# A change to a kernel

A Trainium2 kernel in raw Bass. Each change is traced through the code before it is run; then its result is given, and at the end why.

## The inputs

From the reference program:

~~~python
kernel_name = 'mk_dlrm_tower_d1_rec_r8_d1d704'
~~~

The reference program's inputs, by name, type and shape:

~~~text
dense_ctx: float32 [1024, 16]
ids: int32 [1024, 39]
tbl_0: float32 [1250, 16]
tbl_1: float32 [12500, 16]
tbl_2: float32 [1250, 16]
tbl_3: float32 [12500, 16]
tbl_4: float32 [12500, 16]
tbl_5: float32 [12500, 16]
tbl_6: float32 [125000, 16]
tbl_7: float32 [1000, 16]
tbl_8: float32 [1250, 16]
tbl_9: float32 [12500, 16]
tbl_10: float32 [1000, 16]
tbl_11: float32 [1000, 16]
tbl_12: float32 [125000, 16]
tbl_13: float32 [1250, 16]
tbl_14: float32 [12500, 16]
tbl_15: float32 [125000, 16]
tbl_16: float32 [12500, 16]
tbl_17: float32 [1250, 16]
tbl_18: float32 [12500, 16]
tbl_19: float32 [1000, 16]
tbl_20: float32 [12500, 16]
tbl_21: float32 [1250, 16]
tbl_22: float32 [125000, 16]
tbl_23: float32 [1000, 16]
tbl_24: float32 [1250, 16]
tbl_25: float32 [125000, 16]
tbl_26: float32 [1250, 16]
tbl_27: float32 [12500, 16]
tbl_28: float32 [12500, 16]
tbl_29: float32 [125000, 16]
tbl_30: float32 [12500, 16]
tbl_31: float32 [12500, 16]
tbl_32: float32 [12500, 16]
tbl_33: float32 [1000, 16]
tbl_34: float32 [1250, 16]
tbl_35: float32 [1000, 16]
tbl_36: float32 [1250, 16]
tbl_37: float32 [1250, 16]
tbl_38: float32 [12500, 16]
W_top1: float32 [272, 512]
b_top1: float32 [512]
W_top2: float32 [512, 256]
b_top2: float32 [256]
W_top3: float32 [256, 1]
L0_rec_W1: float32 [128, 39, 39]
L0_rec_b1: float32 [128]
L0_rec_W2: float32 [128, 128, 39]
L0_rec_b2: float32 [128]
~~~

## The kernel

This version passes the check below.

~~~python
from contextlib import ExitStack
import numpy as np
import concourse.bass as bass
from concourse import mybir
from concourse.alu_op_type import AluOpType as ALU
ACT = mybir.ActivationFunctionType
F32 = mybir.dt.float32
F32R = mybir.dt.float32r
I32 = mybir.dt.int32
P = 128
B, M, D = 1024, 39, 16
S = 128
CTX = 16
F1, F2 = 512, 256
BLOCKS = B // P
QUARTERS = 4
DT = D // QUARTERS
N = DT * P
TILES = BLOCKS * QUARTERS
PAIRS = 2 * TILES
SHIFTS = (M + 1) // 2
SC = 3
K1 = SC * M
C1 = -(-SHIFTS // SC)
LAST_ROWS = (SHIFTS - SC * (C1 - 1)) * M
MB = 4
MA = 12
MD = M - MA
D_BANKS = -(-MD // MB)
A_BANKS = -(-MA // MB)
ORDER = "DDADDADDAD"
EARLY = 1
SLOTS = len(ORDER)
TILE_SLOTS = 2 * SLOTS
RING = 3
assert ORDER.count("D") == D_BANKS and ORDER.count("A") == A_BANKS
BK_ACC1, BK_T = 6, 7
STT_PER_PAIR = 2 * MD + 2
ACT_PER_PAIR = 2 * MA
ADDS_PER_PAIR = A_BANKS + 3
LOOKUPS_FIRST = 22
LOOKUPS_PER_PAIR = 5
GROUPS = ((0, 512), (512, 896), (896, 1024))
def fields(kind, j):
    if kind == "D":
        return range(MB * j, min(MB * j + MB, MD))
    return range(MD + MB * j, min(MD + MB * j + MB, M))
def bank_order():
    slots = [[("A", 0, a) for a in range(A_BANKS)] + [("A", 1, a) for a in range(EARLY)]]
    for p in range(PAIRS):
        d = a = 0
        for kind in ORDER:
            if kind == "D":
                slots.append([("D", p, d)])
                d += 1
            else:
                ahead, bank = divmod(EARLY + a, A_BANKS)
                slots.append([("A", p + 1 + ahead, bank)] if p + 1 + ahead < PAIRS else [])
                a += 1
    return slots
BANK_SLOTS = bank_order()
BANKS = [bank for banks in BANK_SLOTS for bank in banks]
NTH = {bank: n for n, bank in enumerate(BANKS)}
def stt_count(p, j):
    return p * STT_PER_PAIR + 2 * sum(len(fields("D", k)) for k in range(j + 1)) + 2 * (j == D_BANKS - 1)
def act_count(p, j):
    return p * ACT_PER_PAIR + 2 * sum(len(fields("A", k)) for k in range(j + 1))
def layer1_step(p, s):
    slot = SLOTS * p + s
    if slot <= C1:
        return 1, slot
    t, k = divmod(slot - 9, TILE_SLOTS)
    t += 2
    return (t, k // 2) if t < TILES and k % 2 == 0 and k // 2 <= C1 and slot >= 9 else None
def turn_step(p, s):
    t = p // 2 + 2
    return t if p % 2 == 0 and s == 4 and t < TILES else None
def block_step(p, s):
    return p // 8 - 1 if p % 8 == 0 and p and s == 6 else None
MLP_AT = {}
for g, tile in ((0, 17), (1, 29)):
    for c, s in enumerate((0, 6, 10, 14)):
        MLP_AT[TILE_SLOTS * tile + s] = (g, 1, c)
    for c, s in enumerate((0, 6)):
        MLP_AT[TILE_SLOTS * (tile + 1) + s] = (g, 2, c)
    MLP_AT[TILE_SLOTS * (tile + 1) + 10] = (g, 3, 0)
def mlp_step(p, s):
    return MLP_AT.get(SLOTS * p + s)
def staging_uses():
    uses = [("turn", 0), ("turn", 1), ("expand", 0, C1 - 1)]
    for p in range(PAIRS):
        for s in range(SLOTS):
            if (step := layer1_step(p, s)) and step[1] < C1:
                uses.append(("expand", *step))
            if (t := turn_step(p, s)) is not None:
                uses.append(("turn", t))
            if (i := block_step(p, s)) is not None:
                uses.append(("sums", i))
            if step := mlp_step(p, s):
                uses.append(("mlp", *step))
    uses.append(("sums", BLOCKS - 1))
    return {use: n for n, use in enumerate(uses)}
STAGED = staging_uses()
STAGING = list(STAGED)
MLP_STEPS = [use[1:] for use in STAGING if use[0] == "mlp"]
def cin_tower(nc, tables, ids, w1a, w1b, fold, w2, b2, sel, ident, wt1, wt1c, bt1, wt2, bt2, wt3, ctx_t, out):
    with ExitStack() as stack:
        def sb(name, shape, dt=F32):
            return stack.enter_context(nc.sbuf_tensor(name, shape, dt))
        def sem(name):
            return stack.enter_context(nc.semaphore(name))
        ps = stack.enter_context(nc.psum_tensor("ps", [P, 8, N], F32))
        ids_sb = sb("ids_sb", [P, BLOCKS, M], I32)
        e = sb("e", [P, BLOCKS, M * D])
        e_hl = sb("e_hl", [P, 2 * M, D])
        x0t = sb("x0t", [2 * M, 2, N], F32R)
        sel_st = sb("sel_st", [2 * M, C1, K1])
        sel_r = sb("sel_r", [2 * M, C1, K1], F32R)
        ident_sb = sb("ident_sb", [P, P])
        w1_sb = sb("w1_sb", [K1, C1, S])
        w1b_sb = sb("w1b_sb", [K1, C1, S])
        fold_sb = sb("fold_sb", [K1, C1, M])
        b2_sb = sb("b2_sb", [P, S])
        w2_st = sb("w2_st", [P, M * S])
        w2h = sb("w2h", [P, M * S], F32R)
        w2l = sb("w2l", [P, M * S], F32R)
        z1 = sb("z1", [P, 2, N])
        z1_last = sb("z1_last", [P, N])
        x1 = sb("x1", [S, 2, N])
        x1h = sb("x1h", [S, 2, N], F32R)
        x1l = sb("x1l", [S, 2, N], F32R)
        fy = sb("fy", [P, 2, 2, MA, S])
        fsum = sb("fsum", [P, 2, 2, S])
        acc = sb("acc", [P, 2, S])
        p2 = sb("p2", [P, 2, S])
        p2s = sb("p2s", [P, S])
        xs = sb("xs", [S, 2 * P])
        xt = sb("xt", [S, P])
        p1 = sb("p1", [S, B])
        p2t = sb("p2t", [S, B])
        bt1_sb = sb("bt1_sb", [P, F1 // P])
        bt2_sb = sb("bt2_sb", [P, F2 // P])
        wt1_sb = sb("wt1_sb", [P, 2, F1])
        wt1c_sb = sb("wt1c_sb", [CTX, F1])
        wt2_sb = sb("wt2_sb", [P, F1 // P, F2])
        wt3_sb = sb("wt3_sb", [P, F2 // P])
        ctx_sb = sb("ctx_sb", [CTX, B])
        hid1 = sb("hid1", [P, F1 // P, N])
        hid2 = sb("hid2", [P, F2 // P, N])
        y_sb = sb("y_sb", [1, B])
        s_ids = sem("s_ids")
        s_ids_all = sem("s_ids_all")
        s_sel = sem("s_sel")
        s_w1 = sem("s_w1")
        s_w2 = sem("s_w2")
        s_const = sem("s_const")
        s_mlpw = sem("s_mlpw")
        s_look = [sem(f"s_look{i}") for i in range(BLOCKS)]
        s_eh = sem("s_eh")
        s_el = sem("s_el")
        s_selr = sem("s_selr")
        s_w2h = sem("s_w2h")
        s_w2l = sem("s_w2l")
        s_w1sum = sem("s_w1sum")
        s_fold = sem("s_fold")
        s_w1ok = sem("s_w1ok")
        s_full = sem("s_full")
        s_x0t = sem("s_x0t")
        s_rep0 = sem("s_rep0")
        s_ones = sem("s_ones")
        s_z1 = sem("s_z1")
        s_mm1 = sem("s_mm1")
        s_x1h = sem("s_x1h")
        s_x1 = sem("s_x1")
        s_x1l = sem("s_x1l")
        s_y = sem("s_y")
        s_stt = sem("s_stt")
        s_fy = sem("s_fy")
        s_fsum = sem("s_fsum")
        s_p1 = sem("s_p1")
        s_p2s = sem("s_p2s")
        s_p2t = sem("s_p2t")
        s_hid = sem("s_hid")
        s_tail_mm = sem("s_tail_mm")
        s_tail = sem("s_tail")
        s_out = sem("s_out")
        constants = ((ident_sb[:], ident), (b2_sb[:], b2))
        mlp_weights = ((wt1_sb[:], wt1), (wt1c_sb[:], wt1c), (wt2_sb[:], wt2), (wt3_sb[:], wt3), (bt1_sb[:], bt1),
                       (bt2_sb[:], bt2), (ctx_sb[:], ctx_t))
        def emb(p, sub, m):
            d = DT * ((p // 2) % QUARTERS) + 2 * (p % 2) + sub
            return e[:, p // 8, m * D + d:m * D + d + 1]
        def y_bank(n, sub, width):
            return ps[:, 2 * (n % RING) + sub, 0:width]
        def drained(n):
            kind, p, j = BANKS[n]
            return (s_stt, stt_count(p, j)) if kind == "D" else (s_fy, act_count(p, j))
        def z1_of(t, v):
            return z1_last if v == C1 - 1 else z1[:, v % 2, :]
        def p1_ops(t):
            return 3 * t - -(-t // QUARTERS)
        with nc.Block() as block:
            @block.sync
            def _(sp):
                sp.dma_start(ids_sb[:, 0, :], ids[0:P, :]).then_inc(s_ids, 16)
                sp.dma_start(sel_st[:], sel).then_inc(s_sel, 16)
                sp.dma_start(ids_sb[:, 1:BLOCKS, :],
                             ids[P:B, :].rearrange("(t p) m -> p t m", p=P)).then_inc(s_ids_all, 16)
                for dst, src in ((w1_sb[:], w1a), (w1b_sb[:], w1b), (fold_sb[:], fold)):
                    sp.dma_start(dst, src).then_inc(s_w1, 16)
                for dst, src in constants:
                    sp.dma_start(dst, src).then_inc(s_const, 16)
                sp.dma_start(w2_st[:], w2).then_inc(s_w2, 16)
                for dst, src in mlp_weights:
                    sp.dma_start(dst, src).then_inc(s_mlpw, 16)
                sp.wait_ge(s_tail, 7)
                sp.dma_start(out, y_sb[:]).then_inc(s_out, 16)
                sp.wait_ge(s_out, 16)
            @block.gpsimd
            def _(pool):
                def look_up(n):
                    i, m = divmod(n, M)
                    nc.gpsimd.indirect_dma_start(
                        e[:, i, m * D:(m + 1) * D], None, tables[m], bass.IndirectOffsetOnAxis(ids_sb[:, i, m:m + 1], 0)
                    ).then_inc(s_look[i], 16)
                def added(p, k, j, out, a, b):
                    pool.wait_ge(s_fy, act_count(p, j))
                    if k:
                        pool.wait_ge(s_fsum, ADDS_PER_PAIR * p + k)
                    nc.gpsimd.tensor_tensor(out, a, b, ALU.add).then_inc(s_fsum, 1)
                def first_fields(p):
                    f = fy[:, p % 2, :, 0, :]
                    added(p, 0, 0, f, f, b2_sb[:].rearrange("p (o s) -> p o s", o=1).to_broadcast([P, 2, S]))
                def more_fields(p, j):
                    f, more = fy[:, p % 2, :, 0:4, :], fy[:, p % 2, :, MB * j:MB * (j + 1), :]
                    added(p, j, j, f, f, more)
                    if j == A_BANKS - 2:
                        added(p, j + 1, j, fy[:, p % 2, :, 0:2, :], fy[:, p % 2, :, 0:2, :], fy[:, p % 2, :, 2:4, :])
                def last_fields(p):
                    h, j = p % 2, A_BANKS - 1
                    last = MB * j
                    added(p, j + 1, j, fy[:, h, :, last:last + 2, :], fy[:, h, :, last:last + 2, :],
                          fy[:, h, :, last + 2:last + 4, :])
                    added(p, j + 2, j, fy[:, h, :, 0:2, :], fy[:, h, :, 0:2, :], fy[:, h, :, last:last + 2, :])
                    if p >= 2:
                        pool.wait_ge(s_stt, stt_count(p - 2, 0))
                    added(p, j + 3, j, fsum[:, h, :, :], fy[:, h, :, 0, :], fy[:, h, :, 1, :])
                def position_sum(t):
                    i, q = divmod(t, QUARTERS)
                    n, mine = p1_ops(t), p1[:, i * P:(i + 1) * P]
                    pool.wait_ge(s_x1, t + 1)
                    if t:
                        pool.wait_ge(s_p1, n)
                    nc.gpsimd.tensor_tensor(xs[:], x1[:, t % 2, 0:2 * P], x1[:, t % 2, 2 * P:4 * P],
                                            ALU.add).then_inc(s_p1, 1)
                    pool.wait_ge(s_p1, n + 1)
                    nc.gpsimd.tensor_tensor(xt[:] if q else mine, xs[:, 0:P], xs[:, P:2 * P], ALU.add).then_inc(s_p1, 1)
                    if q:
                        pool.wait_ge(s_p1, n + 2)
                        nc.gpsimd.tensor_tensor(mine, mine, xt[:], ALU.add).then_inc(s_p1, 1)
                pool.wait_ge(s_ids, 16)
                for n in range(M):
                    look_up(n)
                pool.wait_ge(s_ids_all, 16)
                for n in range(M, M + LOOKUPS_FIRST):
                    look_up(n)
                pool.wait_ge(s_const, 16 * len(constants))
                first_fields(0)
                for j in range(1, A_BANKS - 1):
                    more_fields(0, j)
                last_fields(0)
                position_sum(0)
                first_fields(1)
                n = M + LOOKUPS_FIRST
                for p in range(PAIRS):
                    share = LOOKUPS_PER_PAIR + (p < 6)
                    for j in range(1, A_BANKS):
                        step = share * j // A_BANKS - share * (j - 1) // A_BANKS
                        for k in range(n, min(n + step, BLOCKS * M)):
                            look_up(k)
                        n += step
                        if p + 1 < PAIRS:
                            more_fields(p + 1, j) if j < A_BANKS - 1 else last_fields(p + 1)
                    if p % 2 == 0 and p // 2 + 1 < TILES:
                        position_sum(p // 2 + 1)
                    step = share - share * (A_BANKS - 1) // A_BANKS
                    for k in range(n, min(n + step, BLOCKS * M)):
                        look_up(k)
                    n += step
                    if p + 2 < PAIRS:
                        first_fields(p + 2)
            @block.scalar
            def _(act):
                def scaled_fields(p, j):
                    nth = NTH["A", p, j]
                    if j == 0 and p >= 2:
                        act.wait_ge(s_fsum, ADDS_PER_PAIR * (p - 1))
                    act.wait_ge(s_y, nth + 1)
                    for k, m in enumerate(fields("A", j)):
                        for sub in range(2):
                            nc.scalar.activation(fy[:, p % 2, sub, m - MD, :], ps[:, 2 * (nth % RING) + sub, k * S:(k + 1) * S],
                                                 ACT.Copy, scale=emb(p, sub, m)).then_inc(s_fy, 1)
                def turned(t):
                    act.wait_ge(s_full, STAGED["turn", t] + 1)
                    if t >= 2:
                        act.wait_ge(s_mm1, C1 * (t - 1))
                    nc.scalar.activation(x0t[:, t % 2, :], ps[0:2 * M, BK_T, :], ACT.Copy).then_inc(s_x0t, 1)
                def square(t, v):
                    k = C1 * t + v
                    if t == 0 and v < C1 - 1:
                        act.wait_ge(s_rep0, v + 1)
                        src = ps[0:K1, v, :]
                    else:
                        act.wait_ge(s_full, STAGED["expand", t, v] + 1)
                        src = ps[0:K1, BK_T, :]
                    if k >= 2:
                        act.wait_ge(s_mm1, k - 1)
                    if k == C1 - 1:
                        act.wait_ge(s_ones, 1)
                    rows = SC * M if v < C1 - 1 else LAST_ROWS
                    nc.scalar.activation(z1_of(t, v)[0:rows], src[0:rows], ACT.Square).then_inc(s_z1, 1)
                def first_layer(t):
                    act.wait_ge(s_mm1, C1 * (t + 1))
                    if t >= 2:
                        act.wait_ge(s_y, NTH["D", 2 * (t - 2) + 1, D_BANKS - 1] + 1)
                    nc.scalar.activation(x1h[:, t % 2, :], ps[:, BK_ACC1, :], ACT.Relu).then_inc(s_x1h, 1)
                    if t >= 2:
                        act.wait_ge(s_p1, p1_ops(t - 1))
                    nc.scalar.activation(x1[:, t % 2, :], ps[:, BK_ACC1, :], ACT.Relu, scale=0.5).then_inc(s_x1, 1)
                def high_part(i):
                    act.wait_ge(s_look[i], 16 * M)
                    if i:
                        act.wait_ge(s_full, STAGED["turn", QUARTERS * i - 1] + 1)
                    nc.scalar.activation(e_hl[:, 0:M, :].bitcast(F32R), e[:, i, :].rearrange("p (m d) -> p m d", d=D),
                                         ACT.Copy).then_inc(s_eh, 1)
                def sums_turned(i):
                    act.wait_ge(s_full, STAGED["sums", i] + 1)
                    nc.scalar.activation(p2t[:, i * P:(i + 1) * P], ps[:, BK_T, 0:P], ACT.Copy).then_inc(s_p2t, 1)
                def mlp(g, layer, c):
                    lo, hi = GROUPS[g]
                    n = hi - lo
                    act.wait_ge(s_full, STAGED["mlp", g, layer, c] + 1)
                    if layer == 1:
                        nc.scalar.activation(hid1[:, c, 0:n], ps[:, BK_T, 0:n], ACT.Relu,
                                             bias=bt1_sb[:, c:c + 1]).then_inc(s_hid, 1)
                    elif layer == 2:
                        nc.scalar.activation(hid2[:, c, 0:n], ps[:, BK_T, 0:n], ACT.Relu,
                                             bias=bt2_sb[:, c:c + 1]).then_inc(s_hid, 1)
                    else:
                        nc.scalar.activation(y_sb[:, lo:hi], ps[0:1, BK_T, 0:n], ACT.Copy).then_inc(s_hid, 1)
                act.wait_ge(s_sel, 16)
                nc.scalar.activation(sel_r[:], sel_st[:], ACT.Copy).then_inc(s_selr, 1)
                act.wait_ge(s_fold, 1)
                nc.scalar.activation(w1_sb[0:M, 0, :], ps[0:M, BK_ACC1, 0:S], ACT.Copy).then_inc(s_w1ok, 1)
                act.wait_ge(s_w2, 16)
                nc.scalar.activation(w2h[:], w2_st[:], ACT.Copy, scale=0.5).then_inc(s_w2h, 1)
                high_part(0)
                turned(0)
                turned(1)
                for v in range(C1):
                    square(0, v)
                first_layer(0)
                for _, p, j in BANK_SLOTS[0]:
                    scaled_fields(p, j)
                for p in range(PAIRS):
                    for s in range(SLOTS):
                        if step := layer1_step(p, s):
                            if step[1] < C1:
                                square(*step)
                            else:
                                first_layer(step[0])
                        if (t := turn_step(p, s)) is not None:
                            turned(t)
                        if (i := block_step(p, s)) is not None:
                            sums_turned(i)
                        if step := mlp_step(p, s):
                            mlp(*step)
                        for kind, q, j in BANK_SLOTS[1 + SLOTS * p + s]:
                            if kind == "A":
                                scaled_fields(q, j)
                        if p % 8 == 3 and s == 5 and p // 8 + 1 < BLOCKS:
                            high_part(p // 8 + 1)
                sums_turned(BLOCKS - 1)
                lo, hi = GROUPS[2]
                n = hi - lo
                for c in range(F1 // P):
                    act.wait_ge(s_tail_mm, c + 1)
                    nc.scalar.activation(hid1[:, c, 0:n], ps[:, c, 0:n], ACT.Relu, bias=bt1_sb[:, c:c + 1]).then_inc(s_tail, 1)
                for c in range(F2 // P):
                    act.wait_ge(s_tail_mm, F1 // P + c + 1)
                    nc.scalar.activation(hid2[:, c, 0:n], ps[:, F1 // P + c, 0:n], ACT.Relu,
                                         bias=bt2_sb[:, c:c + 1]).then_inc(s_tail, 1)
                act.wait_ge(s_tail_mm, F1 // P + F2 // P + 1)
                nc.scalar.activation(y_sb[:, lo:hi], ps[0:1, BK_ACC1, 0:n], ACT.Copy).then_inc(s_tail, 1)
            @block.vector
            def _(dve):
                def low_part(i):
                    dve.wait_ge(s_eh, i + 1)
                    nc.vector.tensor_tensor(e_hl[:, M:2 * M, :], e[:, i, :].rearrange("p (m d) -> p m d", d=D),
                                            e_hl[:, 0:M, :], ALU.subtract).then_inc(s_el, 1)
                def first_layer_low(t):
                    dve.wait_ge(s_x1, t + 1)
                    nc.vector.scalar_tensor_tensor(x1l[:, t % 2, :], ps[:, BK_ACC1, :], 0.0, x1h[:, t % 2, :], ALU.max,
                                                   ALU.subtract).then_inc(s_x1l, 1)
                nc.vector.memset(z1_last[:], 1.0).then_inc(s_ones, 1)
                dve.wait_ge(s_w1, 3 * 16)
                nc.vector.tensor_tensor(w1_sb[:], w1_sb[:], w1b_sb[:], ALU.add).then_inc(s_w1sum, 1)
                low_part(0)
                dve.wait_ge(s_w2h, 1)
                nc.vector.scalar_tensor_tensor(w2l[:], w2_st[:], 0.5, w2h[:], ALU.mult, ALU.subtract).then_inc(s_w2l, 1)
                first_layer_low(0)
                for p in range(PAIRS):
                    n = p * STT_PER_PAIR
                    for j in range(D_BANKS):
                        nth = NTH["D", p, j]
                        dve.wait_ge(s_y, nth + 1)
                        for k, m in enumerate(fields("D", j)):
                            for sub in range(2):
                                if m == 0:
                                    dve.wait_ge(s_fsum, ADDS_PER_PAIR * (p + 1))
                                if n >= 2:
                                    dve.wait_ge(s_stt, n - 1)
                                y = ps[:, 2 * (nth % RING) + sub, k * S:(k + 1) * S]
                                nc.vector.scalar_tensor_tensor(
                                    acc[:, sub, :] if m < MD - 1 else y, y, emb(p, sub, m),
                                    acc[:, sub, :] if m else fsum[:, p % 2, sub, :], ALU.mult, ALU.add).then_inc(s_stt, 1)
                                n += 1
                        if p % 2 == 0 and j == (3 if p else 5) and p // 2 + 1 < TILES:
                            first_layer_low(p // 2 + 1)
                        if p % 8 == 3 and j == 5 and p // 8 + 1 < BLOCKS:
                            low_part(p // 8 + 1)
                    for sub in range(2):
                        x2 = ps[:, 2 * (nth % RING) + sub, k * S:(k + 1) * S]
                        dve.wait_ge(s_stt, n - 1)
                        if p % 8 == 0:
                            if p:
                                dve.wait_ge(s_p2s, p // 8)
                            nc.vector.tensor_scalar(p2[:, sub, :], x2, 0.0, None, ALU.max).then_inc(s_stt, 1)
                        else:
                            nc.vector.scalar_tensor_tensor(p2[:, sub, :], x2, 0.0, p2[:, sub, :], ALU.max,
                                                           ALU.add).then_inc(s_stt, 1)
                        n += 1
                    if p % 8 == 7:
                        dve.wait_ge(s_stt, n)
                        if p > 8:
                            dve.wait_ge(s_full, STAGED["sums", p // 8 - 1] + 1)
                        nc.vector.tensor_tensor(p2s[:], p2[:, 0, :], p2[:, 1, :], ALU.add).then_inc(s_p2s, 1)
            @block.tensor
            def _(pe):
                def staging(use):
                    if STAGED[use]:
                        kind, *at = STAGING[STAGED[use] - 1]
                        if kind == "turn":
                            pe.wait_ge(s_x0t, at[0] + 1)
                        elif kind == "expand":
                            pe.wait_ge(s_z1, C1 * at[0] + at[1] + 1)
                        elif kind == "sums":
                            pe.wait_ge(s_p2t, at[0] + 1)
                        else:
                            pe.wait_ge(s_hid, MLP_STEPS.index(tuple(at)) + 1)
                def turn(t):
                    pe.wait_ge(s_el, t // QUARTERS + 1)
                    staging(("turn", t))
                    for d in range(DT):
                        mm = nc.tensor.transpose(ps[0:2 * M, BK_T, d * P:(d + 1) * P],
                                                 e_hl[:, :, DT * (t % QUARTERS) + d], ident_sb[:])
                    mm.then_inc(s_full, 1)
                def expand(t, v):
                    if v == 0:
                        pe.wait_ge(s_x0t, t + 1)
                    if t == 0 and v < C1 - 1:
                        nc.tensor.matmul(ps[0:K1, v, :], sel_r[:, v, :], x0t[:, t % 2, :], start=True,
                                         stop=True).then_inc(s_rep0, 1)
                    else:
                        staging(("expand", t, v))
                        nc.tensor.matmul(ps[0:K1, BK_T, :], sel_r[:, v, :], x0t[:, t % 2, :], start=True,
                                         stop=True).then_inc(s_full, 1)
                def layer1(t, v):
                    k = C1 * t + v
                    if v == 0 and t:
                        pe.wait_ge(s_x1l, t)
                    pe.wait_ge(s_z1, k + 1)
                    rows = K1 if v < C1 - 1 else LAST_ROWS + 1
                    nc.tensor.matmul(ps[:, BK_ACC1, :], w1_sb[0:rows, v, :], z1_of(t, v)[0:rows], start=(v == 0),
                                     stop=(v == C1 - 1)).then_inc(s_mm1, 1)
                def layer1_at(t, v):
                    if v < C1:
                        expand(t, v)
                    if v:
                        layer1(t, v - 1)
                def layer2(nth):
                    kind, p, j = BANKS[nth]
                    t, half, mine = p // 2, p % 2, fields(kind, j)
                    if half == 0 and kind == "A" and j == 0:
                        pe.wait_ge(s_x1l, t + 1)
                    if nth >= RING:
                        pe.wait_ge(*drained(nth - RING))
                    cols = slice(mine.start * S, mine.stop * S)
                    for sub in range(2):
                        at = slice((2 * half + sub) * P, (2 * half + sub + 1) * P)
                        y = y_bank(nth, sub, len(mine) * S)
                        nc.tensor.matmul(y, x1h[:, t % 2, at], w2h[:, cols], start=True, stop=False)
                        nc.tensor.matmul(y, x1h[:, t % 2, at], w2l[:, cols], start=False, stop=False)
                        mm = nc.tensor.matmul(y, x1l[:, t % 2, at], w2h[:, cols], start=False, stop=True)
                    mm.then_inc(s_y, 1)
                def sums(i):
                    pe.wait_ge(s_p2s, i + 1)
                    staging(("sums", i))
                    nc.tensor.transpose(ps[:, BK_T, 0:P], p2s[:], ident_sb[:]).then_inc(s_full, 1)
                def mlp(g, layer, c):
                    lo, hi = GROUPS[g]
                    f, y = slice(c * P, (c + 1) * P), ps[:, BK_T, 0:hi - lo]
                    if layer == 1:
                        if c == 0:
                            pe.wait_ge(s_mlpw, 16 * len(mlp_weights))
                            pe.wait_ge(s_p2t, hi // P)
                            pe.wait_ge(s_p1, p1_ops(QUARTERS * hi // P))
                        terms = [(wt1_sb[:, 0, f], p1[:, lo:hi]), (wt1_sb[:, 1, f], p2t[:, lo:hi]),
                                 (wt1c_sb[:, f], ctx_sb[:, lo:hi])]
                    elif layer == 2:
                        pe.wait_ge(s_hid, 7 * g + 4)
                        terms = [(wt2_sb[:, k, f], hid1[:, k, 0:hi - lo]) for k in range(F1 // P)]
                    else:
                        pe.wait_ge(s_hid, 7 * g + 6)
                        y = ps[0:1, BK_T, 0:hi - lo]
                        terms = [(wt3_sb[:, k:k + 1], hid2[:, k, 0:hi - lo]) for k in range(F2 // P)]
                    staging(("mlp", g, layer, c))
                    for k, (w, x) in enumerate(terms):
                        mm = nc.tensor.matmul(y, w, x, start=(k == 0), stop=(k == len(terms) - 1))
                    mm.then_inc(s_full, 1)
                pe.wait_ge(s_const, 16 * len(constants))
                pe.wait_ge(s_w1sum, 1)
                for v in range(C1):
                    mm = nc.tensor.matmul(ps[0:M, BK_ACC1, 0:S], fold_sb[:, v, :], w1_sb[:, v, :], start=(v == 0),
                                          stop=(v == C1 - 1))
                mm.then_inc(s_fold, 1)
                turn(0)
                turn(1)
                pe.wait_ge(s_selr, 1)
                pe.wait_ge(s_w1ok, 1)
                for v in range(C1 + 1):
                    layer1_at(0, v)
                pe.wait_ge(s_w2l, 1)
                for bank in BANK_SLOTS[0]:
                    layer2(NTH[bank])
                for p in range(PAIRS):
                    for s in range(SLOTS):
                        for bank in BANK_SLOTS[1 + SLOTS * p + s]:
                            layer2(NTH[bank])
                        if step := layer1_step(p, s):
                            layer1_at(*step)
                        if (t := turn_step(p, s)) is not None:
                            turn(t)
                        if (i := block_step(p, s)) is not None:
                            sums(i)
                        if step := mlp_step(p, s):
                            mlp(*step)
                sums(BLOCKS - 1)
                lo, hi = GROUPS[2]
                n = hi - lo
                pe.wait_ge(s_p1, p1_ops(TILES))
                pe.wait_ge(s_mlpw, 16 * len(mlp_weights))
                for c in range(F1 // P):
                    f = slice(c * P, (c + 1) * P)
                    nc.tensor.matmul(ps[:, c, 0:n], wt1_sb[:, 0, f], p1[:, lo:hi], start=True, stop=False)
                    nc.tensor.matmul(ps[:, c, 0:n], wt1c_sb[:, f], ctx_sb[:, lo:hi], start=False, stop=False)
                pe.wait_ge(s_p2t, BLOCKS)
                for c in range(F1 // P):
                    f = slice(c * P, (c + 1) * P)
                    nc.tensor.matmul(ps[:, c, 0:n], wt1_sb[:, 1, f], p2t[:, lo:hi], start=False, stop=True).then_inc(s_tail_mm, 1)
                for c in range(F2 // P):
                    f = slice(c * P, (c + 1) * P)
                    for k in range(F1 // P):
                        pe.wait_ge(s_tail, k + 1)
                        mm = nc.tensor.matmul(ps[:, F1 // P + c, 0:n], wt2_sb[:, k, f], hid1[:, k, 0:n], start=(k == 0),
                                              stop=(k == F1 // P - 1))
                    mm.then_inc(s_tail_mm, 1)
                for k in range(F2 // P):
                    pe.wait_ge(s_tail, F1 // P + k + 1)
                    mm = nc.tensor.matmul(ps[0:1, BK_ACC1, 0:n], wt3_sb[:, k:k + 1], hid2[:, k, 0:n], start=(k == 0),
                                          stop=(k == F2 // P - 1))
                mm.then_inc(s_tail_mm, 1)
def pair_rows():
    k, p = np.meshgrid(np.arange(C1), np.arange(K1), indexing="ij")
    shift, h = SC * k + p // M, p % M
    return h, (h + shift) % M, shift, shift < SHIFTS
def selection():
    sel = np.zeros((2 * M, C1, K1), np.float32)
    h, m, _, there = pair_rows()
    for p in range(K1):
        for k in range(C1):
            if there[k, p]:
                sel[[h[k, p], m[k, p]], k, p] = 1
    sel[M:] = sel[:M]
    return sel
def kernel(**inputs):
    from concourse import bacc
    from concourse.bass_utils import run_bass_kernel_spmd
    x = {k: np.asarray(v) for k, v in inputs.items()}
    w1 = x["L0_rec_W1"]
    h, m, shift, there = pair_rows()
    w1a, w1b = np.zeros((2, K1, C1, S), w1.dtype)
    kk, pp = np.nonzero(there)
    w1a[pp, kk] = w1[:, h[kk, pp], m[kk, pp]].T
    w1b[pp, kk] = w1[:, m[kk, pp], h[kk, pp]].T
    w1a[LAST_ROWS, -1] = w1b[LAST_ROWS, -1] = x["L0_rec_b1"]
    fold = np.zeros((K1, C1, M), np.float32)
    for row in (h, m):
        fold[pp, kk, row[kk, pp]] = np.where(shift[kk, pp] > 0, -1, 1)
    arrays = {
        "ids": x["ids"],
        "w1a": w1a, "w1b": w1b, "fold": fold,
        "w2": x["L0_rec_W2"].transpose(1, 2, 0).reshape(S, M * S),
        "b2": np.broadcast_to(x["L0_rec_b2"], (P, S)),
        "sel": selection(), "ident": np.eye(P, dtype=np.float32),
        "wt1": x["W_top1"][:2 * S].reshape(2, S, F1).transpose(1, 0, 2), "wt1c": x["W_top1"][2 * S:],
        "bt1": x["b_top1"].reshape(F1 // P, P).T,
        "wt2": x["W_top2"].reshape(F1 // P, P, F2).transpose(1, 0, 2),
        "bt2": x["b_top2"].reshape(F2 // P, P).T,
        "wt3": x["W_top3"].reshape(F2 // P, P).T,
        "ctx_t": x["dense_ctx"].T,
    }
    tables = {f"tbl_{f}": x[f"tbl_{f}"] for f in range(M)}
    nc = bacc.Bacc("TRN2", target_bir_lowering=False, num_devices=1)
    data, aps = {}, {}
    for name, a in {**arrays, **tables}.items():
        data[f"in_{name}"] = np.ascontiguousarray(a)
        aps[name] = nc.dram_tensor(f"in_{name}", a.shape, mybir.dt.from_np(a.dtype), kind="ExternalInput").ap()
    out = nc.dram_tensor("out_y", (B, 1), F32, kind="ExternalOutput").ap()
    cin_tower(nc, [aps[f"tbl_{f}"] for f in range(M)], **{k: aps[k] for k in arrays},
              out=out.rearrange("b o -> o b"))
    r = run_bass_kernel_spmd(nc, [data], core_ids=[0])
    return r.results[0]["out_y"]
~~~

## The check

Each version is built for the chip and then run in the instruction-level simulator with its race detector on. The run must end, and the outputs must be finite and agree with the reference within bounds. A version can fail by a data race, a semaphore race, a deadlock, NaN or inf, wrong values, a read of memory that it has not written, or a refusal by the build. The simulator fills memory that was never written with NaN and refuses most reads of bytes that still belong to an earlier tile.

## Change 1, to the kernel above

~~~diff
--- before.py
+++ after.py
@@ -24,12 +24,12 @@
 C1 = -(-SHIFTS // SC)
 LAST_ROWS = (SHIFTS - SC * (C1 - 1)) * M
 MB = 4
-MA = 12
+MA = 16
 MD = M - MA
 D_BANKS = -(-MD // MB)
 A_BANKS = -(-MA // MB)
-ORDER = "DDADDADDAD"
-EARLY = 1
+ORDER = "DADDADDADA"
+EARLY = 2
 SLOTS = len(ORDER)
 TILE_SLOTS = 2 * SLOTS
 RING = 3
@@ -65,13 +65,13 @@
     return p * STT_PER_PAIR + 2 * sum(len(fields("D", k)) for k in range(j + 1)) + 2 * (j == D_BANKS - 1)
 def act_count(p, j):
     return p * ACT_PER_PAIR + 2 * sum(len(fields("A", k)) for k in range(j + 1))
-def layer1_step(p, s):
+def layer1_steps(p, s):
     slot = SLOTS * p + s
-    if slot <= C1:
-        return 1, slot
+    if 2 * slot <= C1:
+        return [(1, v) for v in (2 * slot, 2 * slot + 1) if v <= C1]
     t, k = divmod(slot - 9, TILE_SLOTS)
     t += 2
-    return (t, k // 2) if t < TILES and k % 2 == 0 and k // 2 <= C1 and slot >= 9 else None
+    return [(t, k // 2)] if t < TILES and k % 2 == 0 and k // 2 <= C1 and slot >= 9 else []
 def turn_step(p, s):
     t = p // 2 + 2
     return t if p % 2 == 0 and s == 4 and t < TILES else None
@@ -90,8 +90,7 @@
     uses = [("turn", 0), ("turn", 1), ("expand", 0, C1 - 1)]
     for p in range(PAIRS):
         for s in range(SLOTS):
-            if (step := layer1_step(p, s)) and step[1] < C1:
-                uses.append(("expand", *step))
+            uses += [("expand", t, v) for t, v in layer1_steps(p, s) if v < C1]
             if (t := turn_step(p, s)) is not None:
                 uses.append(("turn", t))
             if (i := block_step(p, s)) is not None:
@@ -364,11 +363,11 @@
                     scaled_fields(p, j)
                 for p in range(PAIRS):
                     for s in range(SLOTS):
-                        if step := layer1_step(p, s):
-                            if step[1] < C1:
-                                square(*step)
+                        for t, v in layer1_steps(p, s):
+                            if v < C1:
+                                square(t, v)
                             else:
-                                first_layer(step[0])
+                                first_layer(t)
                         if (t := turn_step(p, s)) is not None:
                             turned(t)
                         if (i := block_step(p, s)) is not None:
@@ -425,7 +424,7 @@
                                     acc[:, sub, :] if m < MD - 1 else y, y, emb(p, sub, m),
                                     acc[:, sub, :] if m else fsum[:, p % 2, sub, :], ALU.mult, ALU.add).then_inc(s_stt, 1)
                                 n += 1
-                        if p % 2 == 0 and j == (3 if p else 5) and p // 2 + 1 < TILES:
+                        if p % 2 == 0 and j == 3 and p // 2 + 1 < TILES:
                             first_layer_low(p // 2 + 1)
                         if p % 8 == 3 and j == 5 and p // 8 + 1 < BLOCKS:
                             low_part(p // 8 + 1)
@@ -547,8 +546,8 @@
                     for s in range(SLOTS):
                         for bank in BANK_SLOTS[1 + SLOTS * p + s]:
                             layer2(NTH[bank])
-                        if step := layer1_step(p, s):
-                            layer1_at(*step)
+                        for t, v in layer1_steps(p, s):
+                            layer1_at(t, v)
                         if (t := turn_step(p, s)) is not None:
                             turn(t)
                         if (i := block_step(p, s)) is not None:
~~~

### Trace

1. Diff hunks, in order.
- Constants: MA 12→16, so MD 27→23, D_BANKS 7→6, A_BANKS 3→4. ORDER becomes "DADDADDADA" and EARLY 2. Touched: fy's shape, BANKS, all of s_fy, s_stt, s_fsum and s_y.
- `layer1_steps` now returns a list; tile 1 takes two steps per slot in slots 0–3.
- `staging_uses` loops over that list: order of bank 7 uses, s_full values.
- Scalar loop: square/first_layer per list item.
- Vector: `first_layer_low(p // 2 + 1)` always at j == 3, formerly j == 5 for p == 0 (x1l, s_x1l).
- Tensor loop: layer1_at per list item.

2. Constants. ORDER holds D at 0,2,3,5,6,8 and A at 1,4,7,9: six and four, so the assert holds. D fields are 0–3, …, 16–19, 20–22; A fields are 23–26, 27–30, 31–34, 35–38. All 39 fields are covered once, and A indices `m - MD` run 0–15, inside fy.

3. Space. fy is 2·2·16·128·4 = 32768 bytes per partition, up 8192. The tensors through w2l make 106044, z1 to x1l 18432 more (124476), fy 157244, fsum to p2t 171580, and bt1 to y_sb 202332. Usable space is about 208 KiB; about 10 KiB remains.

4. Do pool's adds still number ADDS_PER_PAIR = 7? first_fields makes k=0. more_fields(1) makes k=1. more_fields(2) makes k=2 and, as j == A_BANKS - 2, k=3. last_fields makes k=4,5,6. Seven. Arithmetic: fields 4–7 and 8–11 fold into 0–3, then 2–3 into 0–1; with last=12, 14–15 fold into 12–13, those into 0–1, then fsum takes the two. All 16 fields plus b2 enter once. Each add waits for the preceding ones by `7p+k`, which covers cross-core hazards between Pool instructions.

5. Bank order. BANK_SLOTS[0] is A(0,0..3), A(1,0), A(1,1): n=0–5. For pair p, divmod(2+a, 4) gives A(p+1,2), A(p+1,3), A(p+2,0), A(p+2,1). So pair 0 continues D(0,0)=6, A(1,2)=7, D=8, D=9, A(1,3)=10, D=11, D=12, A(2,0)=13, D(0,5)=14, A(2,1)=15. A banks come in ascending order, so `act_count` = 32p + 8(j+1) matches the scalar issue order. stt_count is 48p + 8(j+1), with 48p+48 for j=5; the vector loop increments 46 + 2 = 48. They agree.

6. Does reuse of fy race, now that two banks run early? A(p+2,0) is issued in pair p slot 7 and waits `s_fsum >= 7(p+1)`, which is every add of pair p, the earlier owner of half p%2. Banks 1–3 follow on the same queue. The wait closes it.

7. Does that wait form a cycle? Adds of pair p finish in pool iteration p-1: they need A(p,3), scaled in pair p-1 slot 4, and `stt_count(p - 2, 0)`. Before it, pool runs position_sum (first_layer at slot 3 of an even pair) and first_fields(p), which needs A(p,0) of pair p-2 slot 7. All lie earlier than pair p slot 7. For p=0 the adds come before the pool loop and need only n=0–3 and constants. The vector engine's field 0 in pair p needs the same add. No back edge.

8. Ring of three. n=6 waits n=3, n=7 waits A(1,0), n=8 waits A(1,1), all scaled ahead of the scalar loop. n=9 waits D(0,0), which needs s_fsum ≥ 7. n=10 waits A(1,2), scaled in slot 1 after squares (1,2) and (1,3), whose tensor work is in slot 1 too. A middle trip is the same pattern. Since every reuse of a bank pair in the ring from n=3 on waits for `drained(nth - RING)`, PE's writes there stay apart from the accesses that drain the earlier bank.

9. Tile 1's doubled steps. Slots 0–3 give v = (0,1),(2,3),(4,5),(6,7). In slot 0 PE issues expand(1,0), then expand(1,1) after s_z1 ≥ 8, then layer1(1,0). Is there a cycle through z1? square(1,1), k=8, waits s_mm1 ≥ 7: all tile 0. square(1,2), k=9, waits 8 = layer1(1,0), issued in slot 0. expand(1,3) needs square(1,2); square(1,3) needs 9 = layer1(1,1), issued just after expand(1,2). The last, square(1,6), k=13, needs 12 = layer1(1,4), issued in slot 2. z1[v%2] was read by k-2 or earlier (k-3 across tiles), which k-1 covers. No cycle and no overwrite.

10. Slots 4–8 return []: slot ≥ 9 fails. Slot 9 gives (2,0). staging_uses appends expands, turn, sums, mlp in the same order as both engines issue them, so s_full positions and the previous-user waits match. turned(2) at slot 4 waits s_mm1 ≥ 7, so expand(0,*) is done with x0t[0].

11. Can x1l come too late for A(2,0) at slot 7? PE waits `s_x1l >= 2`. DVE runs first_layer_low(1) after D(0,3), n=11, slot 5; it waits s_x1 ≥ 2 from first_layer(1) at scalar slot 3. That needs s_mm1 ≥ 14: layer1(1,6), PE slot 3. All precede slot 7. With the old j == 5, D(0,5) at slot 8 would have followed the wait; the hunk moves it ahead. For even p generally, first_layer(t) falls at 20t-17, pair 2t-2 slot 3, so the same ordering holds.

12. Overwrite of x1h[t%2]: first_layer(t) waits s_y for D(2t-3,5). A(2t-3,3) was issued in pair 2t-4, and A(2t-2,0..1) read the other half. x1l is covered as DVE has already waited for that D bank. Bank 6: layer1(2,0) at slot 11 waits s_x1l ≥ 2, after both scalar reads and the DVE read.

13. low_part at `j == 5` is now after the last D bank. `nth` and `k` (k=2) still name D(p,5) for x2. It waits s_eh from pair 3 slot 5; turn(4) needs s_el in pair 4 slot 4. PE work after D(3,5) can stall on its drain, but act's high_part depends only on lookups and an earlier turn. Lookups by pool iteration 2: 39+22+18 = 79 ≥ 78; by iteration 9: 97+20 = 117 ≥ 117, needed at pair 11. The order still allows it.

14. Early scaling reads e's block: A(8,0) in pair 6 follows high_part(1)'s s_look wait in pair 3 on the same queue.

15. Tail: last A is A(63,3) in pair 62; later D banks wait for its drain. sums(7) waits s_p2s ≥ 8, so all D banks are drained before banks 0–5 are reused.

16. Forecast: no fault found. The riskiest new access is A(2,0) reading x1h/x1l of tile 1 at slot 7, closed by `pe.wait_ge(s_x1l, t + 1)` together with first_layer_low at j == 3. The version should pass.

Verdict before the run: it passes the check (chance of passing: 93 in 100).

### Result

The version passed the check. It also gave the right result on a Trainium2 chip.

## Why change 1 passed

A near version deadlocked:

~~~text
DeadlockException: Deadlock detected!
simulate(): machine quiescent with 7 timeline(s) still parked — deadlock:
  Core 0: DVE waits for PE, PE waits for DVE.
  Core 0: DVE is stuck at I-6034 (EventSemaphore, just before kernel.py:424): s_y (Sem132) is 13 and must be >= 15. PE I-12893 (Matmult, kernel.py:504) would add 1, but comes 6 instructions after I-12887, where PE is stuck; 626 more instructions would add to it.
  Core 0: PE is stuck at I-12887 (EventSemaphore, just before kernel.py:502): s_x1l (Sem131) is 1 and must be >= 2. DVE I-6047 (TensorScalarPtr, kernel.py:403) would add 1, but comes 7 instructions after I-6034, where DVE is stuck; 30 more instructions would add to it.
[cut]
~~~

From that version to this one (the hunks that bear on the fault; one other is left out):

~~~diff
--- before.py
+++ after.py
@@ -66,11 +66,11 @@
 def act_count(p, j):
     return p * ACT_PER_PAIR + 2 * sum(len(fields("A", k)) for k in range(j + 1))
-def layer1_step(p, s):
+def layer1_steps(p, s):
     slot = SLOTS * p + s
-    if slot <= C1:
-        return 1, slot
+    if 2 * slot <= C1:
+        return [(1, v) for v in (2 * slot, 2 * slot + 1) if v <= C1]
     t, k = divmod(slot - 9, TILE_SLOTS)
     t += 2
-    return (t, k // 2) if t < TILES and k % 2 == 0 and k // 2 <= C1 and slot >= 9 else None
+    return [(t, k // 2)] if t < TILES and k % 2 == 0 and k // 2 <= C1 and slot >= 9 else []
 def turn_step(p, s):
     t = p // 2 + 2
@@ -365,9 +364,9 @@
                 for p in range(PAIRS):
                     for s in range(SLOTS):
-                        if step := layer1_step(p, s):
-                            if step[1] < C1:
-                                square(*step)
+                        for t, v in layer1_steps(p, s):
+                            if v < C1:
+                                square(t, v)
                             else:
-                                first_layer(step[0])
+                                first_layer(t)
                         if (t := turn_step(p, s)) is not None:
                             turned(t)
@@ -426,5 +425,5 @@
                                     acc[:, sub, :] if m else fsum[:, p % 2, sub, :], ALU.mult, ALU.add).then_inc(s_stt, 1)
                                 n += 1
-                        if p % 2 == 0 and j == (3 if p else 5) and p // 2 + 1 < TILES:
+                        if p % 2 == 0 and j == 3 and p // 2 + 1 < TILES:
                             first_layer_low(p // 2 + 1)
                         if p % 8 == 3 and j == 5 and p // 8 + 1 < BLOCKS:
@@ -548,6 +547,6 @@
                         for bank in BANK_SLOTS[1 + SLOTS * p + s]:
                             layer2(NTH[bank])
-                        if step := layer1_step(p, s):
-                            layer1_at(*step)
+                        for t, v in layer1_steps(p, s):
+                            layer1_at(t, v)
                         if (t := turn_step(p, s)) is not None:
                             turn(t)
~~~

It holds because nothing that tile 1's first layer needs is queued on PE behind bank A(2,0). With `EARLY = 2` and the new `ORDER`, A(2,0) is n=13 in pair 0 slot 7, and PE stops there at `pe.wait_ge(s_x1l, t + 1)`, value 2. Two lines make that reachable. `layer1_steps` takes tile 1 two steps a slot, so `layer1(1, 6)` and `first_layer(1)` fall in slot 3. `j == 3` puts `first_layer_low(1)` after D(0,3), n=11, slot 5.

The near version kept `j == (3 if p else 5)`. Its message shows PE stuck at `s_x1l` 1, needing 2, and DVE at `s_y` 13, needing 15. With 13 banks counted, these are A(2,0) (n=13) and D(0,5) (n=14, `nth + 1` = 15): DVE would do `first_layer_low(1)` only after D(0,5), which PE issues behind A(2,0).

The old pace would block too. With one step a slot, `layer1(1, 6)` comes in slot 7, and PE's loop issues `layer2(NTH[bank])` before `layer1_at` in a slot. `first_layer_low(1)` would then wait for a matmul queued behind PE's own wait, so `j == 3` alone would not do (not run). The rule comes from the code's issue order and waits; the message shows the cycle.

The trace in hindsight. Step 11 decided it: it placed `layer1(1,6)` in slot 3 and `first_layer_low(1)` in slot 5, before the wait at slot 7, and described the cycle that the near version then ran into. It did not say that the doubled pace is needed as well as `j == 3`.

One false step, 4: "Each add waits for the preceding ones by `7p+k`". `if k:` skips that wait for k=0, so six of a pair's seven adds have it. The first add has only its `s_fy` wait, while reuse of its fy half is held by scalar's `act.wait_ge(s_fsum, ADDS_PER_PAIR * (p - 1))`.

The pass agrees with the closed doubts about fy reuse, bank ring, lookups and space.

To carry over. When a change issues a bank of the next tile earlier on an in-order queue, find the wait it carries and check that every step feeding that semaphore, on every engine, is issued before that point, including matmuls on the waiting queue itself.
